# A change to a kernel

A Trainium2 kernel in Tile for eight cores. Each change is traced through the code before it is run; then its result is given, and at the end why.

## The inputs

From the reference program:

~~~python
kernel_name = 'mk_seq_postln_d1_jaxref_r4_426656'
~~~

The reference program's inputs, by name, type and shape, before any split over the cores:

~~~text
L0_attn_x: bfloat16 [4, 512, 512]
L0_attn_Wk: bfloat16 [512, 512]
L0_attn_Wv: bfloat16 [512, 512]
L0_attn_Wo: bfloat16 [512, 512]
L0_attn_ln_gamma: bfloat16 [512]
L0_attn_ln_beta: bfloat16 [512]
L0_ffn_w_gate: bfloat16 [512, 8]
L0_ffn_w_gate_up: bfloat16 [8, 512, 512]
L0_ffn_w_down: bfloat16 [8, 256, 512]
L0_ffn_w_sh_gate_up: bfloat16 [512, 2048]
L0_ffn_w_sh_down: bfloat16 [1024, 512]
~~~

## The kernel

This version passes the check below.

~~~python
import numpy as np
import ml_dtypes
from concourse import mybir, bass
from concourse.libnrt import PhysicalAddress, get_dma_mask_from_physical, logical_to_physical_core_id
BF = mybir.dt.bfloat16
HF = mybir.dt.float16
F32 = mybir.dt.float32
U32 = mybir.dt.uint32
ALU = mybir.AluOpType
ACTF = mybir.ActivationFunctionType
E = mybir.EngineType
ETA = 2.0 / (16 * 32)
EPS = 1e-5
NPRE = 4
WARM = 7
GRP = [list(range(8))]
def input_shard_spec():
    return {"L0_attn_x": (("core_a", "core_b"), "hbm", None)}
def _tables():
    inv = 1.0 / 10000.0 ** (np.arange(0, 32, 2, dtype=np.float32) / 32)
    t = np.arange(512, dtype=np.float32)
    fr = t[:, None] * inv[None, :]
    emb = np.concatenate([fr, fr], -1)
    cos, sin = np.cos(emb), np.sin(emb)
    sin = np.concatenate([-sin[:, :16], sin[:, 16:]], -1)
    cs = np.stack([cos, sin], 1)
    tab = np.zeros((2, 128, 132), np.float16)
    for half in range(2):
        blk = cs[half * 256:(half + 1) * 256].reshape(2, 128, 2, 32).transpose(1, 0, 2, 3)
        tab[half, :, :128] = blk.reshape(128, 128)
        tab[half, :, 128] = half
    return tab
def kernel(tc, ins, outs):
    nc = tc.nc
    x_d = ins["L0_attn_x"][0]
    tab_d = nc.inline_tensor(_tables(), name="ropetab")
    eye = np.eye(128, dtype=np.float32)
    id_d = nc.inline_tensor(eye.astype(ml_dtypes.bfloat16), name="ident")
    idh_d = nc.inline_tensor(eye.astype(np.float16), name="identh")
    SP, ACT, DVE, PE, POOL = nc.sync, nc.scalar, nc.vector, nc.tensor, nc.gpsimd
    with tc.sbuf_pool(name="cst", bufs=1) as cst, tc.sbuf_pool(name="att", bufs=1) as att, \
            tc.sbuf_pool(name="wrk", bufs=2) as wrk, tc.sbuf_pool(name="wts", bufs=1) as wts, \
            tc.psum_pool(name="psA", bufs=1) as psA, \
            tc.manual_schedule(engines={E.PE, E.DVE, E.Activation, E.Pool, E.SP}):
        x_sb = att.tile([128, 2, 512], BF, name="x_sb")
        w_in = {nm: att.tile([128, 4, 512], BF, name=nm) for nm in ("Wk", "Wv", "Wo")}
        ident = cst.tile([128, 128], BF, name="ident_sb")
        ident_h = cst.tile([128, 128], HF, name="ident_h")
        tab = cst.tile([128, 132], HF, name="tab")
        flag = cst.tile([128, 1], F32, name="flag")
        gam = cst.tile([128, 4], BF, name="gam")
        bet = cst.tile([128, 4], BF, name="bet")
        wgate = cst.tile([128, 4, 8], BF, name="wgate")
        SP.dma_start(out=x_sb[:], in_=x_d.rearrange("(t p) d -> p t d", p=128))
        ACT.dma_start(out=ident[:], in_=id_d[:, :])
        def load_w(nm):
            src = ins["L0_attn_" + nm].rearrange("(o p) d -> p o d", p=128)
            SP.dma_start(out=w_in[nm][:, 0:2], in_=src[:, 0:2])
            SP.dma_start(out=w_in[nm][:, 2:4], in_=src[:, 2:4])
        load_w("Wk")
        half = ACT.partition_id() % 2
        ACT.dma_start(out=tab[:], in_=tab_d[bass.ds(half, 1), :, :].rearrange("o p f -> (o p) f"))
        load_w("Wv")
        SP.dma_start(out=ident_h[:], in_=idh_d[:, :])
        load_w("Wo")
        with nc.allow_non_contiguous_dma(reason="tiny"):
            SP.dma_start(out=gam[:], in_=ins["L0_attn_ln_gamma"].rearrange("(k p) -> p k", p=128))
            SP.dma_start(out=bet[:], in_=ins["L0_attn_ln_beta"].rearrange("(k p) -> p k", p=128))
        SP.dma_start(out=wgate[:], in_=ins["L0_ffn_w_gate"].rearrange("(k p) e -> p k e", p=128))
        m1 = flag[:]
        gus, dns, wdma = [], [], []
        sgu_d = ins["L0_ffn_w_sh_gate_up"].rearrange("(k p) (u n f) -> p n k u f", p=128, u=2, n=4)
        sdn_d = ins["L0_ffn_w_sh_down"].rearrange("(n k p) h -> p n k h", p=128, k=2)
        gu_d = ins["L0_ffn_w_gate_up"].rearrange("e (k p) (u f) -> p e k u f", p=128, u=2)
        dn_d = ins["L0_ffn_w_down"].rearrange("e (k p) h -> p e k h", p=128)
        for n in range(12):
            gus.append(wts.tile([128, 4, 2, 256], BF, name=f"gu{n}"))
            dns.append(wts.tile([128, 2, 512], BF, name=f"dn{n}"))
        def load_ffn(n):
            g, d = gus[n], dns[n]
            if n < 4:
                for k in range(4):
                    wdma.append(SP.dma_start(out=g[:, k], in_=sgu_d[:, n, k]))
                wdma.append(SP.dma_start(out=d[:], in_=sdn_d[:, n]))
            else:
                wdma.append(SP.dma_start(out=g[:].rearrange("p k u f -> p k (u f)"), in_=gu_d[:, n - 4].rearrange("p k u f -> p k (u f)")))
                wdma.append(SP.dma_start(out=d[:], in_=dn_d[:, n - 4]))
        for n in range(NPRE):
            load_ffn(n)
        ngx = [att.tile([128, 4, 4, 128], HF, name=f"ngx{t}") for t in range(2)]
        qx = [att.tile([128, 16, 4, 32], HF, name=f"qx{t}") for t in range(2)]
        edx = [att.tile([128, 3, 4, 128], HF, name=f"edx{t}") for t in range(2)]
        e6x = att.tile([128, 4, 128], HF, name="e6x")
        fx = att.tile([128, 4, 128], HF, name="fx")
        ux = att.tile([128, 4, 128], HF, name="ux")
        abx = att.tile([128, 4, 8, 128], HF, name="abx")
        winx = att.tile([128, 4, 128], HF, name="winx")
        n256 = cst.tile([128, 4, 128], HF, name="n256")
        idm = cst.tile([128, 128], HF, name="idm")
        mhalf = cst.tile([128, 1], F32, name="mhalf")
        ones = cst.tile([128, 128], HF, name="ones")
        dum = cst.tile([128, 1], F32, name="dum")
        warm = att.tile([128, 512], BF, name="warm")
        DVE.memset(warm[:], 0.0)
        DVE.memset(dum[:], 0.0)
        ACT.activation(dum[:], dum[:], ACTF.Silu)
        DVE.memset(mhalf[:], -0.5)
        DVE.memset(ngx[0][:], 0.0)
        DVE.memset(ngx[1][:], 0.0)
        POOL.memset(qx[0][:], 0.0)
        POOL.memset(edx[0][:], 0.0)
        POOL.memset(edx[1][:], 0.0)
        POOL.tensor_scalar(n256[:], ident_h[:].unsqueeze(1).to_broadcast([128, 4, 128]), -256.0, None, op0=ALU.mult)
        POOL.memset(qx[1][:], 0.0)
        POOL.memset(e6x[:], 0.0)
        POOL.memset(abx[:, 0:2], 0.0)
        POOL.memset(ones[:], 1.0)
        gam32 = cst.tile([128, 4], F32, name="gam32")
        POOL.tensor_copy(gam32[:], gam[:])
        POOL.tensor_copy(flag[:], tab[:, 128:129])
        betr = cst.tile([128, 4, 128], BF, name="betr")
        POOL.tensor_copy(betr[:], bet[:].unsqueeze(2).to_broadcast([128, 4, 128]))
        iot = cst.tile([128, 8], F32, name="iot")
        POOL.iota(iot[:], pattern=[[1, 8]], base=0, channel_multiplier=0, allow_small_or_imprecise_dtypes=True)
        om = cst.tile([128, 1], F32, name="om")
        POOL.tensor_scalar(om[:], m1, -1.0, 1.0, op0=ALU.mult, op1=ALU.add)
        POOL.tensor_scalar(idm[:], ident_h[:], om[:], None, op0=ALU.mult)
        rc = att.tile([128, 4, 32], F32, name="rc")
        wo_sb = att.tile([128, 4, 32], F32, name="wo_sb")
        got0 = wts.tile([128, 8, 512], BF, name="got0")
        got1 = wts.tile([128, 2, 8, 256], BF, name="got1")
        yo = att.tile([128, 2, 2, 256], BF, name="yo")
        pools = {"s": psA}
        def bank(nm, dt=F32, tag="s"):
            return pools[tag].tile([128, 512], dt, name=nm, tag=tag, bufs=4)
        def copy(eng, out, in_):
            if eng is ACT:
                return ACT.copy(out, in_)
            return eng.tensor_copy(out, in_)
        def g4(ap, k=4):
            return ap.rearrange("p (k i) -> p k i", k=k)
        def apart(insts):
            for n1, i1 in enumerate(insts):
                for i0 in insts[:n1]:
                    if i0.ins.engine != i1.ins.engine:
                        tc.declare_no_dep(i1.ins, i0.ins, reason="different quadrants")
        p = bank("warmp")
        for i in range(WARM):
            PE.matmul(p[:], lhsT=warm[:, 0:128], rhs=warm[:], start=True, stop=True)
        xT = att.tile([128, 4, 256], BF, name="xT")
        for t in range(2):
            p = bank(f"xTp{t}", BF)
            for k in range(4):
                PE.transpose(p[:, k * 128:(k + 1) * 128], x_sb[:, t, k * 128:(k + 1) * 128], ident[:])
            copy(DVE if t == 0 else ACT, xT[:, :, t * 128:(t + 1) * 128], g4(p[:]))
        wT = {nm: att.tile([128, 4, 512], BF, name=nm + "T") for nm in ("Wk", "Wv", "Wo")}
        def w_transpose(nm, o, eng):
            p = bank(f"{nm}p{o}", BF, "s")
            for k in range(4):
                PE.transpose(p[:, k * 128:(k + 1) * 128], w_in[nm][:, o, k * 128:(k + 1) * 128], ident[:])
            copy(eng, wT[nm][:, :, o * 128:(o + 1) * 128], g4(p[:]))
        def proj_part(p, nm, t, o):
            for k in range(4):
                PE.matmul(p[:, o * 128:(o + 1) * 128], lhsT=xT[:, k, t * 128:(t + 1) * 128], rhs=wT[nm][:, k, o * 128:(o + 1) * 128], start=(k == 0), stop=(k == 3))
        def proj(nm, t):
            p = bank(f"{nm}ps{t}")
            for k in range(4):
                PE.matmul(p[:], lhsT=xT[:, k, t * 128:(t + 1) * 128], rhs=wT[nm][:, k, :], start=(k == 0), stop=(k == 3))
            return p
        kv = [att.tile([128, 2, 512], HF, name=f"kv{t}") for t in range(2)]
        kT = [att.tile([128, 4, 128], HF, name=f"kT{t}") for t in range(2)]
        def rope(t, src):
            t1 = wrk.tile([128, 16, 32], HF, name="t1")
            t2 = wrk.tile([128, 16, 2, 16], HF, name="t2")
            cosb = tab[:, t * 64:t * 64 + 32].unsqueeze(1).to_broadcast([128, 16, 32])
            s1 = tab[:, t * 64 + 32:t * 64 + 48].unsqueeze(1).to_broadcast([128, 16, 16])
            s2 = tab[:, t * 64 + 48:t * 64 + 64].unsqueeze(1).to_broadcast([128, 16, 16])
            pv = src.rearrange("p (h a i) -> p h a i", h=16, a=2)
            DVE.tensor_mul(t1[:], src.rearrange("p (h d) -> p h d", h=16), cosb)
            DVE.tensor_mul(t2[:, :, 0], pv[:, :, 1], s1)
            DVE.tensor_mul(t2[:, :, 1], pv[:, :, 0], s2)
            DVE.tensor_add(kv[t][:, 0], t1[:].rearrange("p h d -> p (h d)"), t2[:].rearrange("p h a i -> p (h a i)"))
        def kT_tr(t, eng):
            p = bank(f"kTp{t}", HF)
            for g in range(4):
                PE.transpose(p[:, g * 128:(g + 1) * 128], kv[t][:, 0, g * 128:(g + 1) * 128], ident_h[:])
            copy(eng, kT[t][:], g4(p[:]))
        def gram(t):
            gq = gpool.tile([128, 4, 4, 128], F32, name=f"gq{t}", tag="q")
            for g in range(4):
                for j in range(4):
                    kh = kT[t][32 * j:32 * j + 32, g, :]
                    PE.matmul(gq[:, j, g], lhsT=kh, rhs=kh, start=True, stop=True)
            return gq
        def gram_evac(t, gq, engs):
            ii = []
            for a in range(4):
                blk = (slice(32 * a, 32 * a + 16), slice(None), slice(None), slice(32 * a + 16, 32 * a + 32))
                if engs[a] is DVE:
                    ii.append(DVE.tensor_scalar(ngx[t][blk], gq[blk], ETA, None, op0=ALU.mult))
                else:
                    ii.append(ACT.mul(ngx[t][blk], gq[blk], ETA))
            apart(ii)
        gctx = tc.psum_pool(name="psG", bufs=1)
        gpool = gctx.__enter__()
        w_transpose("Wk", 0, DVE)
        w_transpose("Wk", 1, ACT)
        w_transpose("Wk", 2, DVE)
        kp0 = bank("kp0")
        proj_part(kp0, "Wk", 0, 0)
        w_transpose("Wk", 3, ACT)
        for o in range(1, 4):
            proj_part(kp0, "Wk", 0, o)
        kp1 = proj("Wk", 1)
        rope(0, kp0[:])
        bbx = [att.tile([128, 2, 8, 128], HF, name=f"bbx{i}", tag=("Wk", "WkT")[i]) for i in range(2)]
        POOL.memset(bbx[0][:], 0.0)
        POOL.memset(bbx[1][:], 0.0)
        POOL.memset(abx[:, 2:4], 0.0)
        POOL.memset(winx[:], 0.0)
        kraw = wrk.tile([128, 512], HF, name="kraw", bufs=1)
        ACT.copy(kraw[:], kp1[:])
        w_transpose("Wv", 0, ACT)
        rope(1, kraw[:])
        kT_tr(0, ACT)
        w_transpose("Wv", 1, ACT)
        w_transpose("Wv", 2, ACT)
        gq0 = gram(0)
        w_transpose("Wv", 3, ACT)
        kT_tr(1, DVE)
        vp0 = proj("Wv", 0)
        gram_evac(0, gq0, (DVE, DVE, ACT, ACT))
        ACT.copy(kv[0][:, 1], vp0[:])
        gq1 = gram(1)
        vp1 = proj("Wv", 1)
        gram_evac(1, gq1, (DVE, ACT, DVE, ACT))
        ACT.copy(kv[1][:, 1], vp1[:])
        w_transpose("Wo", 0, ACT)
        gctx.__exit__(None, None, None)
        bctx = tc.psum_pool(name="psB", bufs=1)
        pools["b"] = bctx.__enter__()
        p_sb = [att.tile([128, 512], HF, name=f"p_sb{t}") for t in range(2)]
        r_sb = [att.tile([128, 512], HF, name=f"r_sb{t}") for t in range(2)]
        def pq(t):
            for hh in range(2):
                p = bank(f"pq{t}{hh}")
                for h8 in range(8):
                    h = hh * 8 + h8
                    g, j = divmod(h, 4)
                    PE.matmul(p[:, h8 * 64:(h8 + 1) * 64].rearrange("p (u d) -> p u d", u=2), lhsT=ngx[t][:, j, g, :],
                              rhs=kv[t][:, :, h * 32:(h + 1) * 32], start=True, stop=True)
                pv = p[:].rearrange("p (h u d) -> p h u d", u=2, d=32)
                sl = slice(hh * 256, hh * 256 + 256)
                def hd(ap):
                    return ap[:, sl].rearrange("p (h d) -> p h d", d=32)
                DVE.tensor_sub(hd(p_sb[t]), hd(kv[t][:, 0]), pv[:, :, 0])
                ACT.copy(hd(r_sb[t]), pv[:, :, 1])
        def q_out(t, engs):
            for a in range(4):
                rows = slice(32 * a, 32 * a + 32)
                engs[a].tensor_sub(qx[t][rows, :, a, :], kv[t][rows, 1, :].rearrange("p (h d) -> p h d", d=32), r_sb[t][rows, :].rearrange("p (h d) -> p h d", d=32))
        def a_mats(t):
            aq = pools["b"].tile([128, 4, 4, 128], F32, name=f"aq{t}", tag="q", bufs=1)
            PE.matmul(aq[:, 0].rearrange("p g i -> p (g i)"), lhsT=ident_h[:], rhs=n256[:].rearrange("p g i -> p (g i)"), start=True, stop=False)
            for a in (1, 2, 3, 0):
                rows = slice(32 * a, 32 * a + 32)
                for g in range(4):
                    gs = slice(g * 128, g * 128 + 128)
                    kk, pp = kv[t][rows, 0, gs], p_sb[t][rows, gs]
                    if a == 0:
                        PE.matmul(aq[:, 0, g], lhsT=kk, rhs=pp, start=False, stop=(g == 3))
                    else:
                        PE.matmul(aq[:, a, g], lhsT=pp, rhs=kk, start=True, stop=True)
            return aq
        def scaled(eng, dst, src, c):
            if eng is ACT:
                return ACT.mul(dst, src, c)
            return eng.tensor_scalar(dst, src, c, None, op0=ALU.mult)
        def quads(dst, src, c, engs):
            ii = []
            for j in range(4):
                q = slice(32 * j, 32 * j + 32)
                ii.append(scaled(engs[j], dst[q, ..., q], src[q, ..., q], c))
            apart(ii)
        sa = att.tile([128, 3, 8, 32], HF, name="sa")
        sb = att.tile([128, 4, 8, 32], HF, name="sb")
        bb = att.tile([128, 4, 8, 32], F32, name="bb")
        def a_evac(t, aq, engs, engs0):
            quads(edx[t][:], aq[:, 1:4], -ETA, engs)
            ii = []
            for j in range(4):
                q = slice(32 * j, 32 * j + 32)
                ii.append(scaled(engs0[j], sa[q, 0, t * 4:t * 4 + 4], aq[q, 0, :, q], -ETA))
            apart(ii)
        def b_mats(t):
            p = bank(f"bq{t}")
            for g in range(4):
                for j in range(4):
                    h = g * 4 + j
                    PE.matmul(p[32 * j:32 * j + 32, g * 128:(g + 1) * 128], lhsT=kv[t][:, 0, h * 32:(h + 1) * 32],
                              rhs=qx[t][:, h].rearrange("p a d -> p (a d)"), start=True, stop=True)
            v = p[:].rearrange("p (g a d) -> p a g d", g=4, a=4)
            ACT.mul(sb[:, 0, t * 4:t * 4 + 4], v[:, 0], ETA)
            ACT.mul(bb[:, 1:4, t * 4:t * 4 + 4], v[:, 1:4], ETA)
        def expand(dst, src, engs):
            for j in range(4):
                copy(engs[j], dst[32 * j:32 * j + 32, ..., 32 * j:32 * j + 32], src[32 * j:32 * j + 32])
        pT = att.tile([128, 4, 256], HF, name="pT")
        def pT_tr(t, eng):
            p = bank(f"pTp{t}", HF)
            for g in range(4):
                PE.transpose(p[:, g * 128:(g + 1) * 128], p_sb[t][:, g * 128:(g + 1) * 128], ident_h[:])
            copy(eng, pT[:, :, t * 128:(t + 1) * 128], g4(p[:]))
        V4 = (DVE, DVE, DVE, DVE)
        flat = "p g i -> p (g i)"
        pq(0)
        pq(1)
        aq0 = a_mats(0)
        p6 = bank("aq6")
        for g in range(4):
            gs = slice(g * 128, g * 128 + 128)
            PE.matmul(p6[:, gs], lhsT=kv[1][64:96, 0, gs], rhs=p_sb[1][64:96, gs], start=True, stop=True)
        q_out(0, (DVE, DVE, POOL, POOL))
        a_evac(0, aq0, (DVE, ACT, ACT, ACT), (ACT, ACT, DVE, DVE))
        quads(e6x[:], g4(p6[:]), -ETA, (ACT, ACT, DVE, DVE))
        w_transpose("Wo", 1, ACT)
        aq1 = a_mats(1)
        a_evac(1, aq1, (DVE, DVE, ACT, ACT), (DVE, ACT, ACT, ACT))
        b_mats(0)
        q_out(1, (DVE, DVE, POOL, POOL))
        w_transpose("Wo", 2, ACT)
        pf = bank("fp")
        e67 = edx[1]
        PE.matmul(pf[:], lhsT=ident_h[:], rhs=e67[:, 2].rearrange(flat), start=True, stop=False)
        PE.matmul(pf[:], lhsT=ident_h[:], rhs=e67[:, 1].rearrange(flat), start=False, stop=False)
        for g in range(4):
            PE.matmul(pf[:, g * 128:(g + 1) * 128], lhsT=e6x[:, g, :], rhs=e67[:, 2, g, :], start=False, stop=(g == 3))
        b_mats(1)
        copy(DVE, fx[:], g4(pf[:]))
        bctx.__exit__(None, None, None)
        bctx = tc.psum_pool(name="psZ", bufs=1)
        pools["z"] = bctx.__enter__()
        woG = att.tile([128, 4, 512], HF, name="woG", tag="Wv")
        xsT = att.tile([128, 4, 256], HF, name="xsT")
        xpT = att.tile([128, 4, 128], HF, name="xpT")
        def xT_mm(t):
            p = bank(f"xsp{t}")
            for g in range(4):
                for a in range(4):
                    c0 = t * 128 + a * 32
                    PE.matmul(p[:, g * 128 + a * 32:g * 128 + a * 32 + 32], lhsT=(ident_h[:] if a == 0 else abx[:, a - 1, t * 4 + g, :]),
                              rhs=pT[:, g, c0:c0 + 32], start=True, stop=True)
            return p
        for s in range(1, 4):
            pa = bank(f"cha{s}")
            pb = bank(f"chb{s}")
            na = 8 if s < 3 else 4
            PE.matmul(pa[:, 0:na * 32], lhsT=ident_h[:], rhs=sa[:, s - 1, 0:na].rearrange(flat), start=True, stop=False)
            for i in range(na):
                PE.matmul(pa[:, i * 32:i * 32 + 32], lhsT=edx[i // 4][:, s - 1, i % 4, :], rhs=sa[:, s - 1, i], start=False, stop=(i == na - 1))
            PE.matmul(pb[:, 0:256], lhsT=ident_h[:], rhs=sb[:, s - 1].rearrange(flat), start=True, stop=False)
            for i in range(8):
                PE.matmul(pb[:, i * 32:i * 32 + 32], lhsT=edx[i // 4][:, s - 1, i % 4, :], rhs=sb[:, s - 1, i], start=False, stop=(i == 7))
            if s < 3:
                ACT.copy(sa[:, s], g4(pa[:, 0:256], 8))
            else:
                s4a = att.tile([128, 4, 32], HF, name="s4a")
                ACT.copy(s4a[:], g4(pa[:, 0:128]))
            DVE.tensor_add(sb[:, s], g4(pb[:, 0:256], 8), bb[:, s])
            if s == 1:
                expand(abx[:, 1], sa[:, 1], V4)
                expand(abx[:, 0], sa[:, 0], (POOL,) * 4)
                expand(bbx[0][:, 0], sb[:, 0], (POOL,) * 4)
                w_transpose("Wo", 3, ACT)
                pT_tr(0, DVE)
                expand(bbx[0][:, 1], sb[:, 1], V4)
            if s == 2:
                pu = bank("uup")
                for g in range(4):
                    gs = slice(g * 128, g * 128 + 128)
                    PE.matmul(pu[:, gs], lhsT=abx[:, 1, 4 + g, :], rhs=ident_h[:], start=(g == 0), stop=False)
                for g in range(4):
                    gs = slice(g * 128, g * 128 + 128)
                    PE.matmul(pu[:, gs], lhsT=abx[:, 1, 4 + g, :], rhs=fx[:, g, :], start=False, stop=(g == 3))
                copy(ACT, ux[:], g4(pu[:]))
                pT_tr(1, DVE)
                expand(abx[:, 2], sa[:, 2], V4)
            if s == 3:
                px1 = xT_mm(1)
                expand(bbx[1][:, 0], sb[:, 2], V4)
                copy(ACT, xpT[:], g4(px1[:]))
        p = bank("wout")
        pv = g4(p[:, 0:128])
        for g in range(4):
            PE.matmul(pv[:, g], lhsT=ux[:, g, :], rhs=s4a[:, g], start=True, stop=False)
            PE.matmul(pv[:, g], lhsT=ux[:, g, :], rhs=sb[:, 3, g], start=False, stop=True)
        wout_i = DVE.tensor_add(wo_sb[:], pv, sb[:, 3, 4:8])
        npre = len(wdma)
        for n in range(NPRE, 12):
            load_ffn(n)
        for w in wdma[npre:]:
            tc.add_manual_dep(w.ins, wout_i.ins.name, mybir.DependencyInfo(mybir.DependencyClass.Sync, mybir.DependencyReason.DATA), reason="throttle")
        with tc.collective(replica_groups=GRP, shared_outs=[rc[:], got0[:], got1[:]], sems=4) as cc:
            for arm in tc.SwitchCoreId([E.Pool], n=128):
                base = arm.logical - arm.logical % 8
                peer = PhysicalAddress.from_phys(logical_to_physical_core_id(base + (arm.logical % 8 ^ 1)))
                cc.remote_dma(rc[:], wo_sb[:], remote_sem=cc.sems[0], pid=peer.pnc, routing_id=peer.rid,
                              dma_engine_mask=get_dma_mask_from_physical(arm.pa.phys, peer.phys))
            expand(abx[:, 3, 0:4], s4a[:], V4)
            expand(bbx[1][:, 1, 0:4], sb[:, 3, 0:4], V4)
            zb = [[bank(f"zb{t}{hf}", F32, "z") for hf in range(2)] for t in range(2)]
            def zcol(t, g):
                return zb[t][g // 2][:, (g % 2) * 128:(g % 2) * 128 + 128]
            for t in range(2):
                for hf in range(2):
                    PE.matmul(zb[t][hf][:, 0:256], lhsT=ident_h[:], rhs=r_sb[t][:, hf * 256:(hf + 1) * 256], start=True, stop=False)
            px0 = xT_mm(0)
            copy(ACT, xsT[:, :, 0:128], g4(px0[:]))
            for t in range(2):
                for g in range(4):
                    for a in range(1, 4):
                        PE.matmul(zcol(t, g)[32 * a:32 * a + 32], lhsT=pT[:, g, t * 128 + a * 32:t * 128 + a * 32 + 32],
                                  rhs=bbx[(a - 1) // 2][:, (a - 1) % 2, t * 4 + g, :], start=False, stop=False)
            p = bank("xsp")
            for g in range(4):
                PE.matmul(p[:, g * 128:(g + 1) * 128], lhsT=abx[:, 3, g, :], rhs=xpT[:, g, :], start=True, stop=True)
            copy(ACT, xsT[:, :, 128:256], g4(p[:]))
            for g in range(4):
                PE.matmul(zcol(0, g), lhsT=xsT[:, g, 0:128], rhs=idm[:], start=False, stop=False)
                PE.matmul(zcol(1, g), lhsT=xpT[:, g, :], rhs=bbx[1][:, 1, g, :], start=False, stop=False)
            for g in range(4):
                PE.matmul(zcol(1, g), lhsT=xsT[:, g, 128:256], rhs=idm[:], start=False, stop=False)
            cc.wait_inc(cc.sems[0], 16, acquire=[rc[:]])
            xb = att.tile([128, 2, 512], F32, name="xb", tag="Wo")
            bw = wrk.tile([128, 512], F32, name="bw", bufs=1)
            wsum = wrk.tile([128, 512], F32, name="wsum", bufs=1)
            def wo_scale():
                for k in range(4):
                    DVE.tensor_scalar(woG[:, k], wT["Wo"][:, k], gam32[:, k:k + 1], None, op0=ALU.mult)
            def beta_row():
                p = bank("bw")
                for k in range(4):
                    PE.matmul(p[:], lhsT=betr[:, k, :], rhs=wT["Wo"][:, k, :], start=(k == 0), stop=(k == 3))
                copy(ACT, bw[:], p[:])
                for t in range(2):
                    POOL.tensor_add(xb[:, t], x_sb[:, t], bw[:])
            def sum_row():
                p = bank("wsum")
                for k in range(4):
                    PE.matmul(p[:], lhsT=ones[:], rhs=woG[:, k, :], start=(k == 0), stop=(k == 3))
                copy(ACT, wsum[:], p[:])
            wo_scale()
            for q_, eng in enumerate((DVE, ACT, DVE, ACT)):
                q = slice(32 * q_, 32 * q_ + 32)
                if eng is ACT:
                    ACT.mul(winx[q, :, q], rc[q], m1[q])
                else:
                    DVE.tensor_scalar(winx[q, :, q], rc[q], m1[q], None, op0=ALU.mult)
            zT = att.tile([128, 4, 256], HF, name="zT")
            x2h = att.tile([128, 2, 512], HF, name="x2h")
            x2T = att.tile([128, 4, 256], HF, name="x2T")
            cbx = att.tile([128, 2, 8, 128], BF, name="cbx", tag="WvT")
            res = [{}, {}]
            def z_mm(t):
                for g in range(4):
                    PE.matmul(zcol(t, g), lhsT=xsT[:, g, t * 128:(t + 1) * 128], rhs=winx[:, g, :], start=False, stop=(g % 2 == 1))
            def stats_a(src, nm):
                stt = wrk.tile([128, 6], F32, name=nm + "st")
                mv = wrk.tile([128, 2], F32, name=nm + "mv")
                DVE.bn_stats(stt[:], src)
                DVE.bn_aggr(mv[:], stt[:])
                return mv
            def stats_b(mv, nm):
                rs = wrk.tile([128, 1], F32, name=nm + "rs")
                DVE.tensor_scalar(rs[:], mv[:, 1:2], EPS, None, op0=ALU.add)
                POOL.tensor_tensor(rs[:], rs[:], mhalf[:], op=ALU.pow)
                return rs
            def z_out(t):
                z16 = wrk.tile([128, 512], HF, name="z16")
                for hf in range(2):
                    copy((DVE, ACT)[hf], z16[:, hf * 256:(hf + 1) * 256], zb[t][hf][:, 0:256])
                p = bank(f"zTp{t}", HF)
                for k in range(4):
                    PE.transpose(p[:, k * 128:(k + 1) * 128], z16[:, k * 128:(k + 1) * 128], ident_h[:])
                copy(ACT, zT[:, :, t * 128:(t + 1) * 128], g4(p[:]))
                res[t]["z16"] = z16
            def z_stats(t):
                res[t]["zmv"] = mv = stats_a(res[t]["z16"][:], "z")
                res[t]["zrs"] = stats_b(mv, "z")
            def z_bias(t):
                nmr = wrk.tile([128, 1], F32, name="nmr")
                DVE.tensor_scalar(nmr[:], res[t]["zmv"][:, 0:1], res[t]["zrs"][:], -1.0, op0=ALU.mult, op1=ALU.mult)
                DVE.scalar_tensor_tensor(xb[:, t], wsum[:], nmr[:], xb[:, t], op0=ALU.mult, op1=ALU.add)
            def wo_mm(t):
                p = bank(f"wops{t}")
                for k in range(4):
                    PE.matmul(p[:], lhsT=zT[:, k, t * 128:(t + 1) * 128], rhs=woG[:, k, :], start=(k == 0), stop=(k == 3))
                hs = wrk.tile([128, 512], F32, name="hs")
                DVE.scalar_tensor_tensor(hs[:], p[:], res[t]["zrs"][:], xb[:, t], op0=ALU.mult, op1=ALU.add)
                mv = stats_a(hs[:], "h")
                rs = stats_b(mv, "h")
                res[t]["h"] = (hs, mv, rs)
            def x2_out(t):
                hs, mv, rs = res[t]["h"]
                DVE.tensor_scalar(x2h[:, t], hs[:], mv[:, 0:1], rs[:], op0=ALU.subtract, op1=ALU.mult)
            def x2_tr(t):
                p = bank(f"x2Tp{t}", HF)
                for k in range(4):
                    PE.transpose(p[:, k * 128:(k + 1) * 128], x2h[:, t, k * 128:(k + 1) * 128], ident_h[:])
                copy(ACT, x2T[:, :, t * 128:(t + 1) * 128], g4(p[:]))
            def router_a(t):
                p = bank(f"lg{t}")
                for k in range(4):
                    PE.matmul(p[:, 0:8], lhsT=x2T[:, k, t * 128:(t + 1) * 128], rhs=wgate[:, k, :], start=(k == 0), stop=(k == 3))
                lg = wrk.tile([128, 8], F32, name="lg")
                DVE.tensor_copy(lg[:], p[:, 0:8])
                m8 = wrk.tile([128, 8], F32, name="m8")
                i8 = wrk.tile([128, 8], U32, name="i8")
                DVE.max(m8[:], lg[:])
                DVE.max_index(i8[:], m8[:], lg[:])
                if8 = wrk.tile([128, 2], F32, name="if8")
                dl = wrk.tile([128, 1], F32, name="dl")
                DVE.tensor_sub(dl[:], m8[:, 1:2], m8[:, 0:1])
                th = wrk.tile([128, 1], F32, name="th")
                ACT.activation(th[:], dl[:], ACTF.Tanh, scale=0.5)
                DVE.tensor_copy(if8[:], i8[:, 0:2])
                res[t]["r"] = (th, if8)
            def router_b(t):
                th, if8 = res[t]["r"]
                w12 = wrk.tile([128, 2], F32, name="w12")
                DVE.tensor_scalar(w12[:, 0:1], th[:], -0.5, 0.5, op0=ALU.mult, op1=ALU.add)
                DVE.tensor_scalar(w12[:, 1:2], th[:], 0.5, 0.5, op0=ALU.mult, op1=ALU.add)
                c1 = wrk.tile([128, 8], F32, name="c1")
                c2 = wrk.tile([128, 8], F32, name="c2")
                cb = wrk.tile([128, 8], BF, name="cb")
                DVE.tensor_scalar(c1[:], iot[:], if8[:, 0:1], w12[:, 0:1], op0=ALU.is_equal, op1=ALU.mult)
                DVE.tensor_scalar(c2[:], iot[:], if8[:, 1:2], w12[:, 1:2], op0=ALU.is_equal, op1=ALU.mult)
                DVE.tensor_add(cb[:], c1[:], c2[:])
                crep = wrk.tile([128, 8, 128], BF, name="crep", bufs=1)
                DVE.tensor_copy(crep[:], cb[:].unsqueeze(2).to_broadcast([128, 8, 128]))
                res[t]["crep"] = crep
            def router_c(t):
                crep = res[t]["crep"]
                for e4 in range(2):
                    p = bank(f"cbp{t}{e4}")
                    for e in range(4):
                        PE.matmul(p[:, e * 128:(e + 1) * 128], lhsT=crep[:, e4 * 4 + e, :], rhs=ident[:], start=True, stop=True)
                    ACT.copy(cbx[:, t, e4 * 4:e4 * 4 + 4].rearrange("p e i -> p (e i)"), p[:])
            z_mm(0)
            z_mm(1)
            z_out(0)
            beta_row()
            sum_row()
            z_stats(0)
            z_out(1)
            z_bias(0)
            wo_mm(0)
            z_stats(1)
            x2_out(0)
            z_bias(1)
            x2_tr(0)
            wo_mm(1)
            acc = [bank(f"acc{t}", F32, "z")[:] for t in range(2)]
            def gate_up(t, n):
                pv = bank("gup")[:].rearrange("p (u f i) -> p u f i", u=2, f=2)
                for u in range(2):
                    for f in range(2):
                        for k in range(4):
                            PE.matmul(pv[:, u, f], lhsT=gus[n][:, k, u, f * 128:(f + 1) * 128], rhs=x2T[:, k, t * 128:(t + 1) * 128], start=(k == 0), stop=(k == 3))
                sl = wrk.tile([128, 2, 128], BF, name="sl")
                a = wrk.tile([128, 2, 128], BF, name="ac")
                ACT.activation(sl[:], pv[:, 0], ACTF.Silu)
                DVE.tensor_mul(a[:], pv[:, 1], sl[:])
                if n >= 4:
                    a2 = wrk.tile([128, 2, 128], BF, name="ac2")
                    DVE.tensor_mul(a2[:], a[:], cbx[:, t, n - 4, :].unsqueeze(1).to_broadcast([128, 2, 128]))
                    a = a2
                return a
            def resid(t):
                PE.matmul(acc[t], lhsT=ident_h[:], rhs=x2h[:, t], start=True, stop=False)
            def down(t, n, a):
                for k in range(2):
                    PE.matmul(acc[t], lhsT=a[:, k, :], rhs=dns[n][:, k, :], start=False, stop=(n == 11 and k == 1))
            def finish_a(t):
                res[t]["ymv"] = mv = stats_a(acc[t], "y")
                res[t]["yrs"] = stats_b(mv, "y")
            def finish_b(t):
                mv, rs = res[t]["ymv"], res[t]["yrs"]
                halves = [(slice(0, 256), yo[:, t, 0]), (slice(256, 512), yo[:, t, 1])] if t else [(slice(0, 512), yo[:, t].rearrange("p h i -> p (h i)"))]
                for sl, dst in halves:
                    DVE.tensor_scalar(dst, acc[t][:, sl], mv[:, 0:1], rs[:], op0=ALU.subtract, op1=ALU.mult)
                for arm in tc.SwitchCoreId([E.Pool], n=128):
                    base = arm.logical - arm.logical % 8
                    r = arm.logical % 8
                    r0 = PhysicalAddress.from_phys(logical_to_physical_core_id(base))
                    for h, (sl, src) in enumerate(halves):
                        cc.remote_dma(got1[:, h, r] if t else got0[:, r], src, remote_sem=cc.sems[1 + t + h], pid=r0.pnc, routing_id=r0.rid,
                                      dma_engine_mask=get_dma_mask_from_physical(arm.pa.phys, r0.phys))
                    if r == 0:
                        for h in range(len(halves)):
                            cc.wait_inc(cc.sems[1 + t + h], 4 * 16 + 4 * 8, acquire=[got1[:, h] if t else got0[:]])
            steps = [(t, n) for t in range(2) for n in range(12)]
            acts = {}
            for i, (t, n) in enumerate(steps):
                acts[t, n] = gate_up(t, n)
                if i == 0:
                    x2_out(1)
                    router_a(0)
                elif i == 1:
                    x2_tr(1)
                    router_b(0)
                elif i == 2:
                    router_c(0)
                    router_a(1)
                elif i == 3:
                    router_b(1)
                elif i == 5:
                    router_c(1)
                if n == 0:
                    resid(t)
                if i:
                    down(*steps[i - 1], acts.pop(steps[i - 1]))
                if (t, n) == (1, 0):
                    finish_a(0)
                if (t, n) == (1, 1):
                    finish_b(0)
            down(1, 11, acts[1, 11])
            finish_a(1)
            finish_b(1)
        bctx.__exit__(None, None, None)
        of = outs[0].rearrange("b s d -> (b s) d").rearrange("(r t p) d -> p t r d", r=8, t=2)
        pieces = [(of[:, 0], got0[:])] + [(of[:, 1, :, h * 256:(h + 1) * 256], got1[:, h]) for h in range(2)]
        for o_ap, g_ap in pieces:
            for arm in tc.SwitchCoreId([E.SP], n=128):
                if arm.logical % 8 == 0:
                    SP.dma_start(out=o_ap, in_=g_ap)
~~~

## The check

Each version is built for the chip and then run in the instruction-level simulator with its race detector on. The run must end, and the outputs must be finite and agree with the reference within bounds. A version can fail by a data race, a semaphore race, a deadlock, NaN or inf, wrong values, a read of memory that it has not written, or a refusal by the build. The simulator fills memory that was never written with NaN and refuses most reads of bytes that still belong to an earlier tile. Tile gives a tile its slot at its first write; tiles of one tag take their slots in the order in which the code first writes them, while other ready work may be reordered; a deadlock over slots is found when the kernel is built. The race detector takes semaphore waits and drains, with what follows from them, as order. Queue order serves between TensorE's matmuls and transposes, except in the row-tile case below; on another engine it does not order a compute instruction's write after an earlier compute instruction's read, whatever the distance. It also counts as data races, when nothing orders them, two engines on one PSUM bank and 32-partition quadrant, reads included; two matmuls from different row tiles of one tiling mode into one bank and quadrant; and two Pool instructions in which different Q7 cores both read or both write the same 16 partitions, the cores being counted from each operand's start partition. A wait on an engine's compute instruction covers its earlier compute instructions. Most reads of SBUF or PSUM bytes last written under another tensor's name are refused, padding included.

## Change 1, to the kernel above

~~~diff
--- before.py
+++ after.py
@@ -13,6 +13,7 @@
 EPS = 1e-5
 NPRE = 4
 WARM = 7
+FILL = 6
 GRP = [list(range(8))]
 def input_shard_spec():
     return {"L0_attn_x": (("core_a", "core_b"), "hbm", None)}
@@ -107,14 +108,14 @@
         DVE.memset(mhalf[:], -0.5)
         DVE.memset(ngx[0][:], 0.0)
         DVE.memset(ngx[1][:], 0.0)
-        POOL.memset(qx[0][:], 0.0)
+        DVE.memset(qx[0][:], 0.0)
         POOL.memset(edx[0][:], 0.0)
         POOL.memset(edx[1][:], 0.0)
         POOL.tensor_scalar(n256[:], ident_h[:].unsqueeze(1).to_broadcast([128, 4, 128]), -256.0, None, op0=ALU.mult)
         POOL.memset(qx[1][:], 0.0)
         POOL.memset(e6x[:], 0.0)
         POOL.memset(abx[:, 0:2], 0.0)
-        POOL.memset(ones[:], 1.0)
+        POOL.memset(ones[:], 1.0 / 512)
         gam32 = cst.tile([128, 4], F32, name="gam32")
         POOL.tensor_copy(gam32[:], gam[:])
         POOL.tensor_copy(flag[:], tab[:, 128:129])
@@ -216,8 +217,6 @@
         bbx = [att.tile([128, 2, 8, 128], HF, name=f"bbx{i}", tag=("Wk", "WkT")[i]) for i in range(2)]
         POOL.memset(bbx[0][:], 0.0)
         POOL.memset(bbx[1][:], 0.0)
-        POOL.memset(abx[:, 2:4], 0.0)
-        POOL.memset(winx[:], 0.0)
         kraw = wrk.tile([128, 512], HF, name="kraw", bufs=1)
         ACT.copy(kraw[:], kp1[:])
         w_transpose("Wv", 0, ACT)
@@ -321,14 +320,17 @@
             gs = slice(g * 128, g * 128 + 128)
             PE.matmul(p6[:, gs], lhsT=kv[1][64:96, 0, gs], rhs=p_sb[1][64:96, gs], start=True, stop=True)
         q_out(0, (DVE, DVE, POOL, POOL))
+        POOL.memset(abx[:, 2:4], 0.0)
+        POOL.memset(winx[:], 0.0)
         a_evac(0, aq0, (DVE, ACT, ACT, ACT), (ACT, ACT, DVE, DVE))
-        quads(e6x[:], g4(p6[:]), -ETA, (ACT, ACT, DVE, DVE))
+        quads(e6x[:], g4(p6[:]), -ETA, (DVE, DVE, DVE, DVE))
         w_transpose("Wo", 1, ACT)
         aq1 = a_mats(1)
         a_evac(1, aq1, (DVE, DVE, ACT, ACT), (DVE, ACT, ACT, ACT))
+        w_transpose("Wo", 2, ACT)
         b_mats(0)
-        q_out(1, (DVE, DVE, POOL, POOL))
-        w_transpose("Wo", 2, ACT)
+        q_out(1, (DVE, DVE, DVE, DVE))
+        w_transpose("Wo", 3, ACT)
         pf = bank("fp")
         e67 = edx[1]
         PE.matmul(pf[:], lhsT=ident_h[:], rhs=e67[:, 2].rearrange(flat), start=True, stop=False)
@@ -336,11 +338,30 @@
         for g in range(4):
             PE.matmul(pf[:, g * 128:(g + 1) * 128], lhsT=e6x[:, g, :], rhs=e67[:, 2, g, :], start=False, stop=(g == 3))
         b_mats(1)
-        copy(DVE, fx[:], g4(pf[:]))
+        woG = att.tile([128, 4, 512], HF, name="woG", tag="Wv")
+        for k in range(4):
+            DVE.tensor_scalar(woG[:, k], wT["Wo"][:, k], gam32[:, k:k + 1], None, op0=ALU.mult)
+        copy(ACT, fx[:], g4(pf[:]))
         bctx.__exit__(None, None, None)
         bctx = tc.psum_pool(name="psZ", bufs=1)
         pools["z"] = bctx.__enter__()
-        woG = att.tile([128, 4, 512], HF, name="woG", tag="Wv")
+        xb = att.tile([128, 2, 512], F32, name="xb", tag="Wo")
+        bw = wrk.tile([128, 512], F32, name="bw", bufs=1)
+        wom = wrk.tile([128, 512], HF, name="wom", bufs=1)
+        def beta_row():
+            p = bank("bw", F32, "z")
+            for k in range(4):
+                PE.matmul(p[:], lhsT=betr[:, k, :], rhs=wT["Wo"][:, k, :], start=(k == 0), stop=(k == 3))
+            copy(ACT, bw[:], p[:])
+        def mean_row():
+            p = bank("wmean", F32, "z")
+            for k in range(4):
+                PE.matmul(p[:], lhsT=ones[:], rhs=woG[:, k, :], start=(k == 0), stop=(k == 3))
+            copy(ACT, wom[:], p[:])
+        def fill(n):
+            p = bank("fill")
+            for _ in range(n):
+                PE.matmul(p[:, 0:256], lhsT=warm[:, 0:128], rhs=warm[:, 0:256], start=True, stop=True)
         xsT = att.tile([128, 4, 256], HF, name="xsT")
         xpT = att.tile([128, 4, 128], HF, name="xpT")
         def xT_mm(t):
@@ -371,9 +392,10 @@
                 expand(abx[:, 1], sa[:, 1], V4)
                 expand(abx[:, 0], sa[:, 0], (POOL,) * 4)
                 expand(bbx[0][:, 0], sb[:, 0], (POOL,) * 4)
-                w_transpose("Wo", 3, ACT)
-                pT_tr(0, DVE)
+                pT_tr(0, ACT)
+                pT_tr(1, ACT)
                 expand(bbx[0][:, 1], sb[:, 1], V4)
+                beta_row()
             if s == 2:
                 pu = bank("uup")
                 for g in range(4):
@@ -383,12 +405,14 @@
                     gs = slice(g * 128, g * 128 + 128)
                     PE.matmul(pu[:, gs], lhsT=abx[:, 1, 4 + g, :], rhs=fx[:, g, :], start=False, stop=(g == 3))
                 copy(ACT, ux[:], g4(pu[:]))
-                pT_tr(1, DVE)
                 expand(abx[:, 2], sa[:, 2], V4)
+                mean_row()
             if s == 3:
                 px1 = xT_mm(1)
                 expand(bbx[1][:, 0], sb[:, 2], V4)
                 copy(ACT, xpT[:], g4(px1[:]))
+                for t in range(2):
+                    POOL.tensor_add(xb[:, t], x_sb[:, t], bw[:])
         p = bank("wout")
         pv = g4(p[:, 0:128])
         for g in range(4):
@@ -431,25 +455,7 @@
             for g in range(4):
                 PE.matmul(zcol(1, g), lhsT=xsT[:, g, 128:256], rhs=idm[:], start=False, stop=False)
             cc.wait_inc(cc.sems[0], 16, acquire=[rc[:]])
-            xb = att.tile([128, 2, 512], F32, name="xb", tag="Wo")
-            bw = wrk.tile([128, 512], F32, name="bw", bufs=1)
-            wsum = wrk.tile([128, 512], F32, name="wsum", bufs=1)
-            def wo_scale():
-                for k in range(4):
-                    DVE.tensor_scalar(woG[:, k], wT["Wo"][:, k], gam32[:, k:k + 1], None, op0=ALU.mult)
-            def beta_row():
-                p = bank("bw")
-                for k in range(4):
-                    PE.matmul(p[:], lhsT=betr[:, k, :], rhs=wT["Wo"][:, k, :], start=(k == 0), stop=(k == 3))
-                copy(ACT, bw[:], p[:])
-                for t in range(2):
-                    POOL.tensor_add(xb[:, t], x_sb[:, t], bw[:])
-            def sum_row():
-                p = bank("wsum")
-                for k in range(4):
-                    PE.matmul(p[:], lhsT=ones[:], rhs=woG[:, k, :], start=(k == 0), stop=(k == 3))
-                copy(ACT, wsum[:], p[:])
-            wo_scale()
+            DVE.tensor_sub(woG[:], woG[:], wom[:].unsqueeze(1).to_broadcast([128, 4, 512]))
             for q_, eng in enumerate((DVE, ACT, DVE, ACT)):
                 q = slice(32 * q_, 32 * q_ + 32)
                 if eng is ACT:
@@ -475,39 +481,39 @@
                 DVE.tensor_scalar(rs[:], mv[:, 1:2], EPS, None, op0=ALU.add)
                 POOL.tensor_tensor(rs[:], rs[:], mhalf[:], op=ALU.pow)
                 return rs
+            def halves_T(t, src, dst, nm):
+                ps = [bank(f"{nm}{t}{hf}", HF) for hf in range(2)]
+                for k in range(4):
+                    PE.transpose(ps[k // 2][:, (k % 2) * 128:(k % 2) * 128 + 128], src[:, k * 128:(k + 1) * 128], ident_h[:])
+                for hf in range(2):
+                    copy((ACT, DVE)[hf], dst[:, hf * 2:hf * 2 + 2, t * 128:(t + 1) * 128], g4(ps[hf][:, 0:256], 2))
             def z_out(t):
                 z16 = wrk.tile([128, 512], HF, name="z16")
                 for hf in range(2):
                     copy((DVE, ACT)[hf], z16[:, hf * 256:(hf + 1) * 256], zb[t][hf][:, 0:256])
-                p = bank(f"zTp{t}", HF)
-                for k in range(4):
-                    PE.transpose(p[:, k * 128:(k + 1) * 128], z16[:, k * 128:(k + 1) * 128], ident_h[:])
-                copy(ACT, zT[:, :, t * 128:(t + 1) * 128], g4(p[:]))
                 res[t]["z16"] = z16
             def z_stats(t):
-                res[t]["zmv"] = mv = stats_a(res[t]["z16"][:], "z")
+                mv = stats_a(res[t]["z16"][:], "z")
                 res[t]["zrs"] = stats_b(mv, "z")
-            def z_bias(t):
-                nmr = wrk.tile([128, 1], F32, name="nmr")
-                DVE.tensor_scalar(nmr[:], res[t]["zmv"][:, 0:1], res[t]["zrs"][:], -1.0, op0=ALU.mult, op1=ALU.mult)
-                DVE.scalar_tensor_tensor(xb[:, t], wsum[:], nmr[:], xb[:, t], op0=ALU.mult, op1=ALU.add)
+            def z_T(t):
+                halves_T(t, res[t]["z16"], zT, "zTp")
             def wo_mm(t):
                 p = bank(f"wops{t}")
                 for k in range(4):
                     PE.matmul(p[:], lhsT=zT[:, k, t * 128:(t + 1) * 128], rhs=woG[:, k, :], start=(k == 0), stop=(k == 3))
+                res[t]["wops"] = p
+            def hs_out(t):
                 hs = wrk.tile([128, 512], F32, name="hs")
-                DVE.scalar_tensor_tensor(hs[:], p[:], res[t]["zrs"][:], xb[:, t], op0=ALU.mult, op1=ALU.add)
-                mv = stats_a(hs[:], "h")
-                rs = stats_b(mv, "h")
-                res[t]["h"] = (hs, mv, rs)
+                DVE.scalar_tensor_tensor(hs[:], res[t]["wops"][:], res[t]["zrs"][:], xb[:, t], op0=ALU.mult, op1=ALU.add)
+                res[t]["hs"] = hs
+            def hs_stats(t):
+                mv = stats_a(res[t]["hs"][:], "h")
+                res[t]["h"] = (res[t]["hs"], mv, stats_b(mv, "h"))
             def x2_out(t):
                 hs, mv, rs = res[t]["h"]
                 DVE.tensor_scalar(x2h[:, t], hs[:], mv[:, 0:1], rs[:], op0=ALU.subtract, op1=ALU.mult)
             def x2_tr(t):
-                p = bank(f"x2Tp{t}", HF)
-                for k in range(4):
-                    PE.transpose(p[:, k * 128:(k + 1) * 128], x2h[:, t, k * 128:(k + 1) * 128], ident_h[:])
-                copy(ACT, x2T[:, :, t * 128:(t + 1) * 128], g4(p[:]))
+                halves_T(t, x2h[:, t], x2T, "x2Tp")
             def router_a(t):
                 p = bank(f"lg{t}")
                 for k in range(4):
@@ -549,17 +555,20 @@
             z_mm(0)
             z_mm(1)
             z_out(0)
-            beta_row()
-            sum_row()
+            z_T(0)
             z_stats(0)
             z_out(1)
-            z_bias(0)
             wo_mm(0)
+            z_T(1)
             z_stats(1)
+            hs_out(0)
+            hs_stats(0)
+            wo_mm(1)
+            hs_out(1)
             x2_out(0)
-            z_bias(1)
+            fill(FILL)
             x2_tr(0)
-            wo_mm(1)
+            hs_stats(1)
             acc = [bank(f"acc{t}", F32, "z")[:] for t in range(2)]
             def gate_up(t, n):
                 pv = bank("gup")[:].rearrange("p (u f i) -> p u f i", u=2, f=2)
~~~

### Trace

1. The diff in order.
 - `FILL = 6`: a count for PE.
 - `DVE.memset(qx[0][:], 0.0)`: Pool becomes DVE.
 - `ones` holds 1/512.
 - The memsets of `abx[:, 2:4]` and `winx` move behind `q_out(0)`, still on Pool.
 - The quads of `e6x` go to DVE, and so does `q_out(1)`.
 - `w_transpose("Wo", 2)` and `("Wo", 3)` come earlier (tag "s").
 - `woG` (tag "Wv") is scaled inside psB's life, and the `fx` copy goes to ACT.
 - `xb` (tag "Wo"), `bw` and the new `wom` move out of the collective. `beta_row` and `mean_row` take banks of tag "z".
 - Both `pT_tr` go to s == 1 on ACT. `xb` is filled by Pool at s == 3.
 - `woG` gets a `tensor_sub` of `wom` after the wait on `sems[0]`.
 - `halves_T` splits two transposes over two "s" banks each. `z_bias`, `wsum` and `nmr` go.
 - `hs_out`, `hs_stats` and `fill` are new, and the calls are reordered.

2. Is the mean still taken out correctly? The old form is rs·(z@woG) − mean·rs·wsum + xb, with wsum the column sum of `woG`. In `mean_row`, p[m, n] = Σ ones·woG over 4 × 128 rows = wsum[n]/512, the same on each partition. `woG − wom` gives z@woG − (Σz)·wsum/512 = z@woG − mean·wsum. `hs_out` multiplies by `zrs` and adds `xb`, so the forms agree. 1/512 is 2^-9, exact in fp16. `ones` has no other reader. Rounding of `wom` and of the new `woG` stays at fp16 level, as for `woG` before; the shift is small beside the bf16 weights.

3. Is all of `wT["Wo"]` written when `woG` reads it? `woG[:, k]` reads all 512 columns, so blocks o = 0..3 are needed. Block 0 comes after gram 1, 1 after `quads(e6x…)`, 2 before `b_mats(0)`, 3 before `pf`. All four ACT copies stand ahead of the DVE scale loop, and Tile makes DVE wait for them. `gam32` is written by Pool early. The tag "Wv" slot is 4 × 512 × 2 = 4096 bytes for both tiles; the old tile's last readers are the four Wv transposes, long before.

4. Can `xb` land on Wo's bytes too early? 2 × 512 × 4 = 4096 bytes equals Wo's 4 × 512 × 2. Its first write is `POOL.tensor_add(xb[:, t], x_sb[:, t], bw[:])` at s == 3; Wo's last reader is now transpose 3, ahead of `pf`. Both t are written, and `bw` is written by ACT at s == 1. Each operand starts at partition 0, so a Q7 core stays on its own partitions.

5. Tag "z", four slots: bw 0, wmean 1, zb00 2, zb01 3, zb10 reuses bw's, zb11 wmean's. The copies that free these two are on ACT at s == 1 and s == 2, ahead of the zb matmuls. acc0 and acc1 are first written in `resid`, after `z_out` has read the zb banks. psZ follows psB, whose `aq` tiles were read by `a_evac` earlier. No tile waits on a reader that stands behind it.

6. Tag "s" around s = 1: cha1, chb1, pTp0, pTp1 fill four. cha1 is freed by `ACT.copy(sa[:, s]…)` and chb1 by the DVE add, both before the next chain. Before the loop: Wop2, bq0, Wop3, fp, then bq1 takes the slot of a read bank; fp is still held until the ACT copy, behind bq1's muls, and nothing between needs its slot.

7. Tag "s" at the tail: zTp00, zTp01, wops0, zTp10, then zTp11 takes the slot freed by the ACT copy of zTp00. wops1 takes the one freed by DVE's copy of zTp01. The fill bank needs one more, freed by the z copies of t = 1 or `hs_out(0)`. x2Tp00 and x2Tp01 follow. Does DVE wait on something behind it? `hs_out(0)` waits on `wo_mm(0)`, which needs zT of t = 0 and the subtracted `woG`; `hs_out(1)` waits on `wo_mm(1)`, which needs DVE's own earlier copy. Every arrow points back in code order, so no cycle appears.

8. Do ACT and DVE share a bank in `halves_T`? `ps[0]` goes to ACT and `ps[1]` to DVE, separate tiles that fill a bank each. Transposes k = 0, 1 write columns 0:256 of the first and k = 2, 3 of the second. `g4(…, 2)` gives [128, 2, 128], matching `dst[:, hf*2:hf*2+2, …]`. By the Trainium skill's PSUM page a 2-byte transpose lands right where runs are even and word-aligned; runs of 128 at offsets 0 and 256 bytes are.

9. The e6x quads: `p6` is now read by DVE alone, so `apart` finds no pair of engines. `q_out(1)` on DVE takes kv and r_sb from the same rows, so both SBUF inputs start in one quadrant, which the Trainium skill's VectorE page asks for. qx[1] is zeroed by Pool first; the write crosses engines and gets a wait. For qx[0], DVE zeroes it, and Pool's rows 64:128 now wait on DVE.

10. The moved memsets: is abx or winx touched before? `abx[:, 2]` is expanded at s == 2, `abx[:, 3]` in the collective, `winx` after the wait on `rc`. All follow in code, with tracked write-after-write. Pool's `q_out(0)` in front writes qx, other memory. `abx[:, 0:2]` keeps its early memset.

11. In-place `DVE.tensor_sub(woG[:], woG[:], wom…)`: `mean_row` reads the old `woG` on PE; that write-after-read is tracked, and besides `wom` comes from ACT after PE has finished. The operands match at [128, 4, 512], both in SBUF from partition 0. Only `wo_mm` reads `woG` later.

12. `fill`: six matmuls of `warm` (memset early) into 256 columns of an fp32 bank that nobody reads; writes of one engine in queue order. It touches no result. Space: `wsum` 2 KiB and `nmr` go, `wom` 1 KiB comes.

13. State of names: `res[t]["zrs"]` is set in `z_stats(t)` before `hs_out(t)`; `res[t]["hs"]` and `["h"]` before `x2_out(t)`; `hs_stats(1)` precedes `x2_out(1)` at i == 0. `zrs` and `hs` have two buffers for two t.

14. Forecast: no fault remains. The riskiest new access is the in-place subtraction on `woG`, closed by its dependence on `wom`, copied from the bank of the matmuls that read the old values. What is left is a numeric margin. A pass is expected.

Verdict before the run: it passes the check (chance of passing: 88 in 100).

### Result

The version passed the check.

## Why change 1 passed

A near version deadlocked:

~~~text
concourse.bass_interp.DeadlockException: Deadlock detected!
Tile wmean_993 (needed by I-994, InstMatmult from kernel.py::359) is waiting for a slot of tag 'z' of pool 'psZ' (bufs=4); all of that tag's slots are held by zb00_924, zb01_925, zb10_926, zb11_927.
If the tiles on a line above must be live at the same time, raise bufs= for their tag or give some of them another tag.
Core 0, ins I-995, InstMatmult from kernel.py::359 deadlocked waiting for instruction I-994, InstMatmult from kernel.py::359 to start in instruction I-995
Core 0, ins I-996, InstMatmult from kernel.py::359 deadlocked waiting for instruction I-995, InstMatmult from kernel.py::359 to start in instruction I-996
[cut]
~~~

From that version to this one:

~~~diff
--- before.py
+++ after.py
@@ -396,4 +396,5 @@
                 pT_tr(1, ACT)
                 expand(bbx[0][:, 1], sb[:, 1], V4)
+                beta_row()
             if s == 2:
                 pu = bank("uup")
@@ -406,5 +407,5 @@
                 copy(ACT, ux[:], g4(pu[:]))
                 expand(abx[:, 2], sa[:, 2], V4)
-                beta_row()
+                mean_row()
             if s == 3:
                 px1 = xT_mm(1)
@@ -455,5 +456,4 @@
                 PE.matmul(zcol(1, g), lhsT=xsT[:, g, 128:256], rhs=idm[:], start=False, stop=False)
             cc.wait_inc(cc.sems[0], 16, acquire=[rc[:]])
-            mean_row()
             DVE.tensor_sub(woG[:], woG[:], wom[:].unsqueeze(1).to_broadcast([128, 4, 512]))
             for q_, eng in enumerate((DVE, ACT, DVE, ACT)):
~~~

The place most likely to break is tag "z" of psZ, which has four slots (`bufs=4`) but now serves eight tiles: bw, wmean, the four zb tiles and the two acc tiles. The four zb tiles are live together from the `r_sb` matmuls until `z_out` copies them out.

The line that keeps it right is `mean_row()` at s == 2; `beta_row()` stands at s == 1 here, and at s == 2 in the near version it was ahead of the zb tiles as well. Both banks are first written, and read out by `copy(ACT, bw[:], p[:])` and `copy(ACT, wom[:], p[:])`, ahead of every zb tile's first write in the code, so zb10 and zb11 can reuse them.

The near version called `mean_row()` after `cc.wait_inc(cc.sems[0], 16, acquire=[rc[:]])`. Its message says wmean waits for a slot of tag 'z' while zb00, zb01, zb10 and zb11 hold all four. Those are released only by the copies of `z_out`, which need `z_mm`, whose PE matmuls stand behind `mean_row`'s on the same engine; the DVE copies of `z_out` also stand behind the `tensor_sub` that waits for `wom`. So wmean waited on work queued behind it. The deciding rules are slots given at first write in code order, which comes from the check's text, and the written order on PE and DVE, which `tc.manual_schedule` fixes here; the message shows who waits and who holds the slots. By the check's text such a deadlock is found when the kernel is built, before any run.

The trace in hindsight. The forecast was right. Step 5 decided it: bw and wmean are taken and read before the zb tiles, so the four slots turn over. Steps 6 and 7 hold: the banks of `fp`, bq1 and the Wo transposes share tag "s", but their reads stand ahead of pTp0 and pTp1 in the code, and those of the xsp banks stand ahead of the tail. Step 8 is loose where it says the tiles "fill a bank each": 512 fp16 elements are 1 KiB, and the two tiles are in separate banks because Tile pads each of these two to one bank. The result settles the "s" order and the numeric margin of step 14 on the simulator; the chip was not run.

To carry over. When a change adds a PSUM tile to a tag whose slots are all held by an accumulation group, and `tc.manual_schedule` fixes the written order, check that its first write and its last read both stand before the first write of the group's tile that needs its slot, or that its first write stands after a copy that frees one of the group's slots.
